# A change to a kernel

A Trainium2 kernel in Tile for eight cores. Each change is traced through the code before it is run; then its result is given, and at the end why.

## The inputs

From the reference program:

~~~python
kernel_name = 'mk_prb_d1_jaxref_r4_88d2cc'
~~~

The reference program's inputs, by name, type and shape, before any split over the cores:

~~~text
L0_attn_x: bfloat16 [16, 512, 256]
L0_attn_Wq: bfloat16 [256, 256]
L0_attn_Wk: bfloat16 [256, 256]
L0_attn_Wv: bfloat16 [256, 256]
L0_attn_Wo: bfloat16 [256, 256]
L0_attn_qn_w: bfloat16 [16]
L0_attn_kn_w: bfloat16 [16]
L0_ffn_centroids: bfloat16 [8, 256]
L0_ffn_ln_g: bfloat16 [256]
L0_ffn_ln_b: bfloat16 [256]
L0_ffn_w1: bfloat16 [8, 256, 1024]
L0_ffn_b1: bfloat16 [8, 1024]
L0_ffn_w2: bfloat16 [8, 1024, 256]
L0_ffn_b2: bfloat16 [8, 256]
~~~

## The kernel

This version passes the check below. Parts that the changes do not touch are left out, as marked.

~~~python
import numpy as np
from statistics import NormalDist
import concourse.bass as bass
import concourse.tile as tile
from concourse import mybir
F32 = mybir.dt.float32
BF16 = mybir.dt.bfloat16
I32 = mybir.dt.int32
ALU = mybir.AluOpType
ACT = mybir.ActivationFunctionType
AX = mybir.AxisListType
GROUPS = [list(range(8))]
SH8 = ("core_a", "core_b", "hbm")
ZS = 33.0
ROUNDS = 3
NS = 24
HALFWIN = 16.0
def input_shard_spec():
    return {
        "L0_ffn_w1": (SH8, None, None),
        "L0_ffn_b1": (SH8, None),
        "L0_ffn_w2": (SH8, None, None),
        "L0_ffn_b2": (SH8, None),
    }
class Plan:
    def __init__(self, nc, t0):
        self.names = {id(nc.vector): "V", id(nc.scalar): "S", id(nc.gpsimd): "G", id(nc.tensor): "T", id(nc.sync): "D"}
        self.t = dict.fromkeys("VSGTD", t0)
        self.acc = {}
        self.pools = {}
        self.order = {}
        self.live = {}
        self.done = set()
        self.lock = None
        self.table = None
    def can_alloc(self, tag):
        o, n = self.order.setdefault(tag, []), self.pools[tag][1]
        return len(o) < n or o[-n] not in self.live
    def alloc(self, tag, shape, dt, name):
        tile = self.pools[tag][0](shape, dt, name)
        o, n = self.order[tag], self.pools[tag][1]
        if len(o) >= n:
            self.acc[tile.tensor.name] = self.acc.get(o[-n], [])
        o.append(tile.tensor.name)
        self.live[tile.tensor.name] = tag
        return tile
    def free(self, tile):
        self.live.pop(tile.tensor.name)
    @staticmethod
    def span(ap):
        off = ap.offset
        if not isinstance(off, int):
            return 0, 1 << 30
        dims = [tuple(d) for d in ap.ap]
        inner = dims[1:]
        if dims[0][0] > 0:
            off %= dims[0][0]
        return off, off + sum(abs(s) * (n - 1) for s, n in inner if isinstance(s, int)) + 1
    def accesses(self, op):
        f, a, k = op
        res = []
        seq = [("out" if i == 0 else "in", v) for i, v in enumerate(a)] + list(k.items())
        for key, v in seq:
            if v is None:
                continue
            if hasattr(v, "ap") and hasattr(v, "axis"):
                v = v.ap
            if hasattr(v, "tensor") and hasattr(v, "ap"):
                lo, hi = self.span(v)
                res.append((v.tensor.name, lo, hi, key in ("out", "accum_out"), v))
        return res
    @staticmethod
    def size(ap):
        n = 1
        for _, c in list(ap.ap)[1:]:
            n *= c
        return n
    def cost(self, eng, op, acc):
        f, a, k = op
        name = f.__name__
        outs = [x[4] for x in acc if x[3]]
        n = max(self.size(x[4]) for x in acc)
        if eng == "D":
            return 0.06, 2.0
        if name == "indirect_dma_start":
            return 0.96, 2.2
        if eng == "T":
            n = self.size(outs[0])
            f32 = any(x[4].dtype == F32 for x in acc if not x[3])
            rows = list(acc[1][4].ap)[0][1]
            return 0.03 + n * 0.00083 * (4 if f32 and name == "matmul" else 1.5 if f32 else 1) * (0.5 if rows == 32 else 1), 0
        if eng == "S":
            c = 0.14 + 0.000746 * n
            fn = str(k["func"])
            tab = "g" if "elu" in fn else "e" if "Copy" not in fn else self.table
            if tab != self.table and self.table:
                c += 1.28
            return c, 0
        fast = all(x[4].dtype == BF16 and "PSUM" not in str(x[4].space) for x in acc if self.size(x[4]) > 8)
        if eng == "G":
            return 0.1 + n * 0.0011, 0
        if fast:
            return 0.07 + n * (0.0003 if name in ("tensor_scalar", "tensor_copy") else 0.00052), 0
        return 0.07 + n * 0.00104, 0
    def ready(self, eng, acc):
        t = 0.0
        for name, lo, hi, wr, _ in acc:
            for l, h, end, e, w in self.acc.get(name, ()):
                if (w or wr) and l < hi and lo < h:
                    t = max(t, end + (0.0 if e == eng == "T" else 0.13 if e == eng else 0.22))
        return t
    def issue(self, eng, op, acc, rdy):
        f, a, k = op
        c, lat = self.cost(eng, op, acc)
        s = max(self.t[eng], rdy)
        self.t[eng] = s + c
        if eng == "S":
            fn = str(k["func"])
            if "Copy" not in fn:
                self.table = "g" if "elu" in fn else "e"
        for name, lo, hi, wr, _ in acc:
            l = self.acc.get(name, [])
            if wr:
                l = [x for x in l if not (lo <= x[0] and x[1] <= hi)]
            if len(l) > 40:
                l = l[-40:]
            self.acc[name] = l + [(lo, hi, s + c + lat, eng, wr)]
        print("PL", eng, [x[0] for x in acc if x[3]][:1], round(s, 2), round(c, 2)); f(*a, **k)
        return s
    def handle(self, v):
        if v[0] == "mark":
            return True, None
        if v[0] == "wait":
            return v[1] in self.done, None
        if v[0] == "alloc":
            return (True, self.alloc(*v[1])) if self.can_alloc(v[1][0]) else (False, None)
# ... lines 137 to 142 left out
    def now(self, gen, marks=None):
        reply = None
        while True:
            try:
                v = gen.send(reply)
            except StopIteration:
                return
            reply = None
            if v[0] == "op":
                v[1][0](*v[1][1], **v[1][2])
            elif v[0] == "call":
                v[1]()
            else:
                ok, reply = self.handle(v)
                assert ok, v
                if v[0] == "mark" and marks is not None:
                    marks -= 1
                    if marks == 0:
                        return
    def run(self, seqs):
        heads = {}
        reply = {}
        seqs = {n: (g, b) for n, g, b in seqs}
        while seqs:
            best = None
            moved = True
            while moved:
                moved = False
                for n in list(seqs):
                    while n in seqs and (n not in heads or heads[n][0] not in ("op", "call")):
                        if n in heads:
                            ok, r = self.handle(heads[n])
                            if not ok:
                                break
                            reply[n] = r
                        moved = True
                        try:
                            v = seqs[n][0].send(reply.pop(n, None))
                        except StopIteration:
                            del seqs[n]
                            heads.pop(n, None)
                            break
                        if v[0] == "op":
                            acc = self.accesses(v[1])
                            eng = self.names[id(v[1][0].__self__)]
                            v = ("op", v[1], eng, acc)
                        heads[n] = v
            for n in seqs:
                v = heads[n]
                if v[0] == "op":
                    _, op, eng, acc = v
                    if eng == "S" and self.lock not in (None, n):
                        continue
                    rdy = self.ready(eng, acc)
                elif v[0] == "call":
                    eng, op, acc = v[2], v, [(x, 0, 1 << 30, False, None) for x in v[3]]
                    rdy = self.ready(eng, acc)
                else:
                    continue
                key = max(self.t[eng], rdy) - seqs[n][1]
                if best is None or key < best[0]:
                    best = (key, n, eng, op, acc, rdy)
            if best is None:
                if not seqs:
                    return
                raise RuntimeError("no sequence can go on: " + str({n: heads[n][:2] for n in seqs}))
            _, n, eng, op, acc, rdy = best
            if op[0] == "call":
                s = max(self.t[eng], rdy)
                self.t[eng] = s + op[5]
                for x in op[4]:
                    self.acc.setdefault(x, []).append((0, 1 << 30, s + op[6], eng, True))
                op[1]()
            else:
                self.issue(eng, op, acc, rdy)
            del heads[n]
def op(f, *a, **k):
    return "op", (f, a, k)
def call(f, eng, reads, writes, dur, lat):
    return "call", f, eng, reads, writes, dur, lat
MARK = ("mark",)
def wait(e):
    return "wait", e
def alloc(*a):
    return "alloc", a
def free(t):
    return "free", t
def kernel(tc, ins, outs):
    nc = tc.nc
    with nc.allow_non_contiguous_dma("small parameter loads"):
        _body(tc, nc, ins, outs)
def _body(tc, nc, ins, outs):
# ... lines 235 to 237 left out
    V, S, G, T = nc.vector, nc.scalar, nc.gpsimd, nc.tensor
# ... lines 239 to 251 left out
    def row(v):
        return np.broadcast_to(np.asarray(v, float).reshape(-1), (128, np.size(v)))
# ... lines 254 to 267 left out
    sc_all = nc.dram_tensor("sc_all", [8, 8, 1024], F32)
    h_all = nc.dram_tensor("h_all", [2, 8, 128, 1024], BF16)
    slot_d = nc.dram_tensor("slot_d", [8448, 1], I32)
    ktok_d = nc.dram_tensor("ktok_d", [8192, 8], F32)
    from contextlib import ExitStack
    with ExitStack() as es:
        P = es.enter_context(tc.sbuf_pool(name="P", bufs=1))
        W = es.enter_context(tc.sbuf_pool(name="W", bufs=2))
# ... lines 276 to 279 left out
        def ptile(shape, dt, name):
            return P.tile(shape, dt, name=name)
        def gps(shape, dt, name):
            return ps_g.tile(shape, dt, name=name, tag="g")
        def cps(shape, dt, name):
            return ps_c.tile(shape, dt, name=name, tag="c")
# ... lines 286 to 299 left out
        def C(n):
            return cst[:, offs[n][0]:offs[n][1]]
# ... lines 302 to 311 left out
        G.tensor_scalar(out=idb[:], in0=iod[:], scalar1=0.0, scalar2=None, op0=ALU.is_equal)
# ... lines 313 to 317 left out
        io256b = ptile([128, 256], BF16, "io256b")
        G.tensor_copy(out=io256b[:], in_=io256[:])
# ... lines 320 to 322 left out
        xnT = ptile([128, 8, 2, 128], BF16, "xnT")
# ... lines 324 to 328 left out
        key = ptile([128, 8, 8], F32, "key")
        kT = ptile([8, 1024], F32, "kT")
        RE = {mybir.EngineType.PE, mybir.EngineType.DVE, mybir.EngineType.Activation}
        def stats(h):
            js = slice(h * 4, h * 4 + 4)
            for j in range(h * 4, h * 4 + 4):
                yield op(V.bn_stats, out=st[:, j, :], in_=xo[:, j, :])
            for j in range(h * 4, h * 4 + 4):
                yield op(V.bn_aggr, out=mv[:, j, :], in_=st[:, j, :])
        def r12(h):
            js = slice(h * 4, h * 4 + 4)
            yield op(S.activation, out=rr[:, 2, js], in_=mv[:, js, 1], func=ACT.Ln, scale=1.0 + 1e-5, bias=eps10[:])
            yield op(S.activation, out=rr[:, 1, js], in_=rr[:, 2, js], func=ACT.Exp, scale=-0.5)
        def xnorm(b):
            for j in range(b * 4, b * 4 + 4):
                yield op(V.tensor_scalar, out=xn[:, j, :], in0=xo[:, j, :], scalar1=mean[:, j:j + 1], scalar2=rr[:, 0, j:j + 1], op0=ALU.subtract, op1=ALU.mult)
        def r1(h):
            js = slice(h * 4, h * 4 + 4)
            yield op(S.activation, out=rr[:, 3, js], in_=mv[:, js, 1], func=ACT.Ln, bias=eps5[:])
            yield op(S.activation, out=rr[:, 0, js], in_=rr[:, 3, js], func=ACT.Exp, scale=-0.5)
        def aps_(shape, dt, name):
            return ps_s.tile(shape, dt, name=name, tag="sp")
        WT = {}
        def wtr(n):
            WT[n] = ptile([128, 2, 256], BF16, "T" + n)
            wps = yield alloc("g", [128, 2, 256], BF16, "wps")
            for a in range(2):
                for k in range(2):
                    yield op(T.transpose, wps[:, k, a * 128:(a + 1) * 128], wraw[n][:, a, k * 128:(k + 1) * 128], idb[:])
            yield op(V.tensor_copy, out=WT[n][:], in_=wps[:])
            yield free(wps)
        qkf = ptile([128, 2], F32, "qkf")
        qw = ptile([128, 1], F32, "qw")
        mq = ptile([128, 2], F32, "mq")
        hsel = ptile([128, 32], BF16, "hsel")
        hexp = ptile([128, 128], BF16, "hexp")
        qh = ptile([128, 2, 1024], BF16, "qh")
        kh = ptile([128, 2, 2, 1024], BF16, "kh")
        R = {}
        def prologue(b):
            bs = slice(b * 512, b * 512 + 512)
            def evac(out, in_):
                if b == 0:
                    return op(S.activation, out=out, in_=in_, func=ACT.Copy)
                else:
                    return op(V.tensor_copy, out=out, in_=in_)
            xps = yield alloc("s", [128, 4, 2, 128], BF16, "xps2")
            for j in range(4):
                for k in range(2):
                    yield op(T.transpose, xps[:, j, k, :], xn[:, b * 4 + j, k * 128:(k + 1) * 128], idb[:])
            yield evac(xnT[:, b * 4:b * 4 + 4], xps[:])
            yield free(xps)
            plan.done.add(("xnT", b))
            yield MARK
            if b == 1:
                yield wait(("qk", 0))
            qk = W.tile([128, 4, 512], BF16, name="qk", bufs=1)
            sq = W.tile([128, 4, 512], BF16, name="sq", tag="sqrs", bufs=1)
            for ni, n in enumerate(["Wk", "Wq"]):
                qps = yield alloc("s", [128, 2, 512], F32, "qps")
                for dt in range(2):
                    for k in range(2):
                        yield op(T.matmul, qps[:, dt, :], lhsT=WT[n][:, k, dt * 128:(dt + 1) * 128], rhs=xnT[:, b * 4:b * 4 + 4, k, :], start=(k == 0), stop=(k == 1))
                yield evac(qk[:, ni * 2:ni * 2 + 2, :], qps[:])
                yield free(qps)
                yield op(V.tensor_tensor, out=sq[:, ni * 2:ni * 2 + 2, :], in0=qk[:, ni * 2:ni * 2 + 2, :], in1=qk[:, ni * 2:ni * 2 + 2, :], op=ALU.mult)
                yield MARK
            msp = yield alloc("g", [128, 512], F32, "msp")
            for i in range(4):
                yield op(T.matmul, msp[32 * i:32 * i + 32, :], lhsT=hsel[:], rhs=sq[:, i, :], start=True, stop=True)
            rl = W.tile([128, 512], F32, name="rl", bufs=1)
            yield op(S.activation, out=rl[:], in_=msp[:], func=ACT.Ln, bias=epsr[:])
            yield free(msp)
            rsq = W.tile([128, 512], BF16, name="rsq", bufs=1)
            yield op(S.activation, out=rsq[:], in_=rl[:], func=ACT.Exp, scale=-0.5)
            yield MARK
            rs = W.tile([128, 4, 512], BF16, name="rs", tag="sqrs", bufs=1)
            for ni in range(2):
                rp = yield alloc("s", [128, 2, 512], F32, "rp")
                for dt in range(2):
                    i = ni * 2 + dt
                    yield op(T.matmul, rp[:, dt, :], lhsT=hexp[32 * i:32 * i + 32, :], rhs=rsq[32 * i:32 * i + 32, :], start=True, stop=True)
                yield evac(rs[:, ni * 2:ni * 2 + 2, :], rp[:])
                yield free(rp)
                if ni == 0:
                    kn = qk[:, 0:2, :]
                    yield op(V.tensor_tensor, out=kn, in0=kn, in1=rs[:, 0:2, :], op=ALU.mult)
                    yield op(V.tensor_scalar, out=kh[:, :, 0, bs], in0=kn, scalar1=mq[:, 0:1], scalar2=None, op0=ALU.mult)
                else:
                    yield op(V.tensor_tensor, out=qh[:, :, bs], in0=qk[:, 2:4, :], in1=rs[:, 2:4, :], op=ALU.mult)
                yield MARK
            yield op(V.tensor_scalar, out=kh[:, :, 1, bs], in0=kn, scalar1=mq[:, 1:2], scalar2=None, op0=ALU.mult)
            plan.done.add(("qk", b))
        def values(b):
            yield wait(("xnT", b))
            for j in range(b * 4, b * 4 + 4, 2):
                vps = yield alloc("g", [128, 2, 256], F32, "vps")
                for i in range(2):
                    for k in range(2):
                        yield op(T.matmul, vps[:, i, :], lhsT=xnT[:, j + i, k, :], rhs=WT["Wv"][:, k, :], start=(k == 0), stop=(k == 1))
                yield op(V.tensor_copy, out=va[:, j:j + 2, :, 0:16], in_=vps[:].rearrange("p j (h d) -> p j h d", d=16))
                yield free(vps)
            plan.done.add(("v", b))
        ons = {}
        probs = {}
        def exponentials(units):
            for b, dt, pr in units:
                yield wait(("qk", b))
                for gg in range(2):
                    probs[b, dt, pr, gg] = []
                    for kt in range(4):
                        sp = yield alloc("s", [128, 2, 512], F32, "sp")
                        for g2 in range(2):
                            g = gg * 2 + g2
                            yield op(T.matmul, sp[:, g2, :], lhsT=kh[32 * g:32 * g + 32, dt, pr, b * 512 + kt * 128:b * 512 + (kt + 1) * 128], rhs=qh[32 * g:32 * g + 32, dt, b * 512:b * 512 + 512], start=True, stop=True)
                        pt = yield alloc("pt", [128, 2, 512], BF16, "pt")
                        yield op(S.activation, out=pt[:], in_=sp[:], func=ACT.Exp)
                        yield free(sp)
                        probs[b, dt, pr, gg].append(pt)
                    plan.done.add(("pt", b, dt, pr, gg))
        def averages(units):
            for b, dt, pr in units:
                yield wait(("v", b))
                if b not in ons:
                    ons[b] = W.tile([128, 4, 256], BF16, name="on")
                for gg in range(2):
                    yield wait(("pt", b, dt, pr, gg))
                    if gg == 0:
                        oacc = yield alloc("o", [128, 4, 4, 17], F32, "oacc")
                    pts = probs[b, dt, pr, gg]
                    for g in (2 * gg, 2 * gg + 1):
                        hd = dt * 8 + 2 * g + pr
                        for qt in range(4):
                            for kt in range(4):
                                yield op(T.matmul, oacc[:, qt, g, :], lhsT=pts[kt][:, g % 2, qt * 128:(qt + 1) * 128], rhs=va[:, b * 4 + kt, hd, :], start=(kt == 0), stop=(kt == 3))
                    for pt in pts:
                        yield free(pt)
                rc = W.tile([128, 4, 4], F32, name="rc")
                yield op(V.reciprocal, out=rc[:], in_=oacc[:, :, :, 16])
                yield op(V.tensor_tensor, out=ons[b][:].rearrange("p q (d g r e) -> p q d g r e", d=2, g=4, r=2)[:, :, dt, :, pr, :], in0=oacc[:, :, :, 0:16], in1=rc[:].unsqueeze(3).to_broadcast([128, 4, 4, 16]), op=ALU.mult)
                yield free(oacc)
                if (dt, pr) == (1, 1):
                    plan.done.add(("on", b))
        def epilogue(b):
            yield wait(("on", b))
            yield wait("xx")
            for qt in range(4):
                j = b * 4 + qt
                tps = yield alloc("g", [128, 2, 128], BF16, "tps")
                for k in range(2):
                    yield op(T.transpose, tps[:, k, :], ons[b][:, qt, k * 128:(k + 1) * 128], idb[:])
                oT = W.tile([128, 2, 128], BF16, name="oT")
                yield op(V.tensor_copy, out=oT[:], in_=tps[:])
                yield free(tps)
                aps = yield alloc("g", [128, 256], F32, "aps")
                for k in range(2):
                    yield op(T.matmul, aps[:], lhsT=oT[:, k, :], rhs=WT["Wo"][:, k, :], start=(k == 0), stop=(k == 1))
                yield op(V.tensor_tensor, out=xx[:, j, :], in0=aps[:], in1=xx[:, j, :], op=ALU.add)
                yield free(aps)
                yield MARK
            plan.done.add(("ep", b))
        trib = ptile([128, 128], BF16, "trib")
        G.tensor_copy(out=trib[:], in_=C("tri"))
# ... lines 492 to 499 left out
        nc.sync.dma_start(out=b1[:], in_=ins["L0_ffn_b1"][0, :].rearrange("(k p) -> p k", p=128))
        b2 = ptile([128, 256], BF16, "b2")
        nc.sync.dma_start(out=b2[:], in_=ins["L0_ffn_b2"][0, :].partition_broadcast(128))
        w1 = ptile([128, 2, 1024], BF16, "w1")
        nc.sync.dma_start(out=w1[:], in_=ins["L0_ffn_w1"][0, :, :].rearrange("(k p) f -> p k f", p=128))
        w2 = ptile([128, 8, 256], BF16, "w2")
        nc.sync.dma_start(out=w2[:], in_=ins["L0_ffn_w2"][0, :, :].rearrange("(k p) f -> p k f", p=128))
        tie_t = ptile([128, 2, 256], F32, "tie_t")
        nc.sync.dma_start(out=tie_t[:].rearrange("p a b -> p (a b)"), in_=tie_d[:, :])
        G.tensor_copy(out=hsel[:], in_=C("hsel"))
        G.tensor_copy(out=hexp[:], in_=C("hexp"))
        xx = ptile([128, 8, 256], F32, "xx")
        K = ptile([128, 8, 64], F32, "K")
        plan = Plan(nc, 25.5)
        plan.pools = {"g": (gps, 2), "c": (cps, 1), "s": (aps_, 2), "o": (lambda s, d, n: ps_o.tile(s, d, name=n), 1), "pt": (lambda s, d, n: W.tile(s, d, name=n, bufs=10), 10)}
        D = ptile([128, 16, 64], F32, "D")
# ... lines 516 to 523 left out
        G.tensor_copy(out=th0[:], in_=C("th0"))
# ... lines 525 to 530 left out
        G.tensor_copy(out=pl[:, :, 0], in_=C("cols")[:, 2:3].to_broadcast([128, 8]))
# ... lines 532 to 535 left out
        G.tensor_copy(out=lngf[:], in_=lng[:])
        G.tensor_copy(out=lnbf[:], in_=lnb[:])
        G.tensor_copy(out=b1f[:], in_=b1[:])
# ... lines 539 to 543 left out
        hinT = ptile([128, 2, 8, 128], BF16, "hinT")
        hT = ptile([128, 8, 1024], BF16, "hT")
        hrow = ptile([128, 8, 256], BF16, "hrow")
        ids = {}
        vp = V.partition_id()
        def gather(i0, i1):
            for i in range(i0, i1):
                yield op(G.indirect_dma_start, out=xg[:, i, :], out_offset=None, in_=x2, in_offset=bass.IndirectOffsetOnAxis(ap=ids[i], axis=0))
# ... lines 552 to 554 left out
        def select():
            th = th0
            for rnd in range(ROUNDS):
                cnt = cnts[rnd]
                prev = D[:, 0, :]
                for e in range(7):
                    al = W.tile([128, 64], F32, name="al", bufs=3)
                    yield op(V.scalar_tensor_tensor, out=al[:], in0=K[:, e, :], scalar=th[:, e:e + 1], in1=prev, op0=ALU.is_lt, op1=ALU.mult, accum_out=cnt[:, e + 1:e + 2])
                    prev = al[:]
                sc2 = W.tile([128, 2, 7], F32, name="sc2")
# ... lines 565 to 571 left out
                if rnd < ROUNDS - 1:
                    th = W.tile([128, 7], F32, name="th")
# ... lines 574 to 584 left out
            rows = ptile([128, 8], F32, "rows")
# ... lines 586 to 588 left out
            yield op(T.matmul, offp[:, 0:8], lhsT=C("tri"), rhs=rows[:], start=True, stop=True)
            yield op(T.matmul, offp[:, 8:16], lhsT=C("ones"), rhs=rows[:], start=True, stop=True)
            offs_t = ptile([128, 16], F32, "offs_t")
            yield op(V.tensor_copy, out=offs_t[:], in_=offp[:, 0:16])
            R["offs_t"] = offs_t
            plan.done.add("offs")
            oo = ptile([128, 2], F32, "oo")
            yield op(V.tensor_scalar, out=oo[:, 0:1], in0=offs_t[:, bass.ds(vp, 1)], scalar1=-2048.0, scalar2=None, op0=ALU.add)
            yield op(V.tensor_tensor, out=own[:], in0=own[:], in1=C("c64"), op=ALU.mult)
            mo = ptile([128, NS], F32, "mo")
            for k in range(NS // 8):
                yield op(V.max, out=mo[:, 8 * k:8 * k + 8], in_=own[:])
                if k < NS // 8 - 1:
                    own2 = W.tile([128, 64], F32, name="own2")
                    yield op(V.match_replace, out=own2[:], in_to_replace=mo[:, 8 * k:8 * k + 8], in_values=own[:], imm_value=0.0)
                    own = own2
            vo = ptile([128, NS], F32, "vo")
            yield op(V.tensor_scalar, out=vo[:], in0=mo[:], scalar1=0.5, scalar2=None, op0=ALU.is_ge)
            osc = ptile([128, NS], F32, "osc")
            yield op(V.scalar_tensor_tensor, out=osc[:], in0=C("ions"), scalar=oo[:, 0:1], in1=vo[:], op0=ALU.add, op1=ALU.mult)
            posi = ptile([128, NS], I32, "posi")
            yield op(V.tensor_scalar, out=posi[:], in0=osc[:], scalar1=2048.0, scalar2=None, op0=ALU.add)
            yield op(V.tensor_scalar, out=posi[:], in0=posi[:], scalar1=127, scalar2=None, op0=ALU.bitwise_and)
            lof = ptile([128, NS], F32, "lof")
            yield op(V.tensor_scalar, out=lof[:], in0=posi[:], scalar1=1.0, scalar2=None, op0=ALU.add)
            hif = ptile([128, NS], F32, "hif")
            yield op(V.scalar_tensor_tensor, out=hif[:], in0=osc[:], scalar=2049.0, in1=lof[:], op0=ALU.add, op1=ALU.subtract)
            co = ptile([128, NS], F32, "co")
            yield op(V.tensor_scalar, out=co[:], in0=mo[:], scalar1=-1.0, scalar2=64.0, op0=ALU.mult, op1=ALU.add)
            oh8 = ptile([128, NS, 8], BF16, "oh8")
            yield op(V.tensor_tensor, out=oh8[:], in0=hif[:].unsqueeze(2).to_broadcast([128, NS, 8]), in1=C("iota8h").unsqueeze(1).to_broadcast([128, NS, 8]), op=ALU.is_equal)
            rhs = ptile([128, NS, 16], BF16, "rhs")
            yield op(V.tensor_scalar, out=rhs[:, :, 0:8], in0=oh8[:], scalar1=C("cols")[:, 2:3], scalar2=None, op0=ALU.mult)
            yield op(V.tensor_tensor, out=rhs[:, :, 8:16], in0=oh8[:], in1=co[:].unsqueeze(2).to_broadcast([128, NS, 8]), op=ALU.mult)
            ohl = ptile([128, NS, 128], BF16, "ohl")
            for c in range(NS):
                yield op(V.tensor_scalar, out=ohl[:, c, :], in0=io256b[:, 0:128], scalar1=lof[:, c:c + 1], scalar2=None, op0=ALU.is_equal)
            yield MARK
            lp = yield alloc("g", [128, 16], F32, "lp")
            for c in range(NS):
                yield op(T.matmul, lp[:], lhsT=ohl[:, c, :], rhs=rhs[:, c, :], start=(c == 0), stop=(c == NS - 1))
            lps = ptile([128, 16], F32, "lps")
            yield op(V.tensor_copy, out=lps[:], in_=lp[:])
            yield free(lp)
            tokf = ptile([128, 8], F32, "tokf")
            yield op(V.scalar_tensor_tensor, out=tokf[:], in0=lps[:, 0:8], scalar=64.0, in1=lps[:, 8:16], op0=ALU.mult, op1=ALU.add)
            toki = ptile([128, 7], I32, "toki")
            yield op(V.tensor_copy, out=toki[:], in_=tokf[:, 0:7])
            ids.update({i: toki[:, i:i + 1] for i in range(7)})
            yield from gather(0, 4)
            plan.done.add("x03")
            U = ptile([128, 7, 64], F32, "U")
            yield op(V.tensor_tensor, out=U[:], in0=D[:, 1:14:2, :], in1=D[:, 2:15:2, :], op=ALU.subtract)
# ... lines 642 to 645 left out
            m8 = ptile([128, 8], F32, "m8")
            yield op(V.max, out=m8[:], in_=amb[:])
            val8 = ptile([128, 8], F32, "val8")
            yield op(V.tensor_scalar, out=val8[:], in0=m8[:], scalar1=0.5, scalar2=0.0, op0=ALU.is_ge, op1=ALU.add, accum_out=namb[:])
            yield MARK
            yield op(T.matmul, offp[:, 16:17], lhsT=C("tri"), rhs=namb[:], start=True, stop=True)
            dv = ptile([128, 8], F32, "dv")
            yield op(V.tensor_copy, out=namb[:], in_=offp[:, 16:17])
# ... lines 654 to 657 left out
            for i in range(8):
                yield op(V.tensor_scalar, out=OHc[:, i, :], in0=io256b[:], scalar1=dv[:, i:i + 1], scalar2=None, op0=ALU.is_equal)
            yield MARK
            pcp = yield alloc("c", [128, 2, 3], F32, "pcp")
# ... lines 662 to 685 left out
        def resolve():
# ... lines 687 to 691 left out
            for e in range(7):
# ... lines 693 to 696 left out
                GT = W.tile([128, 2, 256], BF16, name="GT", bufs=3)
# ... lines 698 to 724 left out
            for t in range(2):
                oh7 = W.tile([128, 128], BF16, name="oh7")
# ... lines 727 to 744 left out
        def rows_definite():
            yield wait("offs")
            offs_t = R["offs_t"]
            M = ptile([128, 8, 64], F32, "M")
# ... lines 749 to 770 left out
        def rows_candidates():
            yield wait("rd")
            yield wait("x7")
            offs_t, pre, sel, cdi = (R[n] for n in ("offs_t", "pre", "sel", "cdi"))
            bc = ptile([128, 8], F32, "bc")
# ... lines 776 to 788 left out
        def prep(i0, i1):
            n = i1 - i0
            yield wait({0: "x03", 4: "x46", 7: "x7"}[i0])
            for i in range(i0, i1):
                yield op(V.bn_stats, out=st2[:, i, :], in_=xg[:, i, :])
                yield op(V.bn_aggr, out=mv2[:, i, :], in_=st2[:, i, :])
            vv = rr2[:, 1, i0:i1]
            yield op(V.tensor_scalar, out=vv, in0=mv2[:, i0:i1, 1], scalar1=1.0 + 1e-5, scalar2=1e-10, op0=ALU.mult, op1=ALU.add)
            yi = W.tile([128, 4], I32, name="yi")
            yield op(V.tensor_scalar, out=yi[:, 0:n], in0=vv.bitcast(I32), scalar1=1, scalar2=None, op0=ALU.logical_shift_right)
            yield op(V.tensor_scalar, out=yi[:, 0:n], in0=yi[:, 0:n], scalar1=-1.0, scalar2=float(0x5F3759DF), op0=ALU.mult, op1=ALU.add)
            y = yi[:].bitcast(F32)[:, 0:n]
            for step in range(3):
                yt = W.tile([128, 4], F32, name="yt")
# ... lines 803 to 805 left out
                y2 = rr2[:, 0, i0:i1] if step == 2 else W.tile([128, 4], F32, name="y2")[:, 0:n]
                yield op(V.tensor_tensor, out=y2, in0=yt[:, 0:n], in1=y, op=ALU.mult)
                y = y2
            for i in range(i0, i1):
                yield op(V.tensor_scalar, out=hn[:, i, :], in0=xg[:, i, :], scalar1=mv2[:, i, 0:1], scalar2=rr2[:, 0, i:i + 1], op0=ALU.subtract, op1=ALU.mult)
            yield MARK
            for k in range(2):
                hps = yield alloc("g", [128, n, 128], BF16, "hps")
                for i in range(i0, i1):
                    yield op(T.transpose, hps[:, i - i0, :], hn[:, i, k * 128:(k + 1) * 128], idb[:])
                yield op(V.tensor_scalar, out=hinT[:, k, i0:i1], in0=hps[:], scalar1=lngf[:, k:k + 1], scalar2=lnbf[:, k:k + 1], op0=ALU.mult, op1=ALU.add)
                yield free(hps)
            plan.done.add(("in", i0))
        def ffn1(i0, i1):
            yield wait(("in", i0))
            for f in range(8):
                fps = yield alloc("g", [128, (i1 - i0) * 128], F32, "fps")
                for k in range(2):
                    yield op(T.matmul, fps[:], lhsT=w1[:, k, f * 128:(f + 1) * 128], rhs=hinT[:, k, i0:i1, :].rearrange("p a b -> p (a b)"), start=(k == 0), stop=(k == 1))
                yield op(S.activation, out=hT[:, f, i0 * 128:i1 * 128], in_=fps[:], func=ACT.Gelu_apprx_tanh, bias=b1f[:, f:f + 1])
                yield free(fps)
            plan.done.add(("hT", i0))
        def ffn2(i0, i1):
            yield wait(("hT", i0))
            for i in range(i0, i1):
                ops = yield alloc("g", [128, 256], F32, "ops")
                for f in range(8):
                    yield op(T.matmul, ops[:], lhsT=hT[:, f, i * 128:(i + 1) * 128], rhs=w2[:, f, :], start=(f == 0), stop=(f == 7))
                yield op(V.tensor_tensor, out=hrow[:, i, :], in0=ops[:], in1=b2[:], op=ALU.add)
                yield free(ops)
        def ret(t):
            with tc.collective(replica_groups=GROUPS, shared_outs=[h_all[t]], sems=1) as cc:
                (recv,) = cc.sems
                inc = cc.remote_dma_broadcast_einops(h_all[t], hrow[:, t * 4:t * 4 + 4, :].rearrange("p j d -> p (j d)"), remote_sem=recv, repeat="R p f -> S R p f")
                cc.wait_inc(recv, inc, acquire=[h_all[t]])
        def start():
            cg = ptile([8, 256], F32, "cg")
            csum = ptile([8, 2], F32, "csum")
            yield op(V.scalar_tensor_tensor, out=cg[:], in0=cen[:], scalar=1.0, in1=g8[:], op0=ALU.mult, op1=ALU.mult, accum_out=csum[:, 0:1])
            yield op(V.tensor_scalar, out=csum[:, 0:1], in0=csum[:, 0:1], scalar1=-1.0 / 256, scalar2=None, op0=ALU.mult)
            yield op(V.tensor_scalar, out=cg[:], in0=cg[:], scalar1=csum[:, 0:1], scalar2=None, op0=ALU.add)
            c3 = ptile([8, 3, 256], BF16, "c3")
# ... lines 848 to 860 left out
            yield op(V.tensor_scalar, out=qw[:], in0=qkf[:, 0:1], scalar1=qkf[:, 1:2], scalar2=0.25, op0=ALU.mult, op1=ALU.mult)
            yield op(V.tensor_scalar, out=mq[:], in0=C("cols")[:, 0:2], scalar1=qw[:], scalar2=None, op0=ALU.mult)
            yield from stats(1)
            yield from r12(0)
            yield from r12(1)
            for h in range(2):
                xps = yield alloc("g", [128, 4, 2, 128], BF16, "xps")
                for j in range(4):
                    for k in range(2):
# ... lines 870 to 904 left out
        def share_keys():
            with tc.collective(replica_groups=GROUPS, shared_outs=[sc_all[:, :, :]], sems=1) as cc:
                (recv,) = cc.sems
                inc = cc.remote_dma_broadcast_einops(sc_all[:, :, :], kT[:], remote_sem=recv, repeat="R p f -> S R p f")
                cc.wait_inc(recv, inc, acquire=[sc_all[:, :, :]])
            for r in range(8):
                eng = nc.sync
                eng.dma_start(out=K[r * 16:(r + 1) * 16], in_=sc_all[r].rearrange("e (n c) -> n e c", c=64))
# ... lines 913 to 916 left out
        def share_out(b):
            with tc.collective(replica_groups=GROUPS, shared_outs=[every[b][:]], sems=1) as cc:
                (recv,) = cc.sems
                inc = cc.remote_dma_broadcast_einops(every[b][:], fo[:, b * 4:b * 4 + 4, :].rearrange("p j d -> p (j d)"), remote_sem=recv, repeat="R p f -> S p R f")
                cc.wait_inc(recv, inc, acquire=[every[b][:]])
        def finish():
            yield wait("ridx")
            yield wait("ret")
            ridx = R["ridx"]
            for b in range(2):
                for j in range(b * 4, b * 4 + 4):
                    yield op(G.indirect_dma_start, out=hb[:, j, :], out_offset=None, in_=h_all[:, :, :, :].rearrange("g r p (j d) -> (g r p j) d", d=256), in_offset=bass.IndirectOffsetOnAxis(ap=ridx[:, j:j + 1], axis=0))
            for b in range(2):
                yield wait(("ep", b))
                for j in range(b * 4, b * 4 + 4):
                    yield op(V.tensor_tensor, out=fo[:, j, :], in0=xx[:, j, :], in1=hb[:, j, :], op=ALU.add)
                yield call(lambda: share_out(b), "G", [fo.tensor.name], [every[b].tensor.name], 1.0, 6.0)
                for hh in range(4):
                    yield op(nc.sync.dma_start, out=o2[b][:, hh * 2:hh * 2 + 2], in_=every[b][:, hh * 2:hh * 2 + 2, :])
        def first_inputs():
            yield from rest0
        def candidate_rows():
            ka = ptile([128, 64, 8], F32, "ka")
            yield op(G.tensor_copy, out=ka[:], in_=K[:].rearrange("p e c -> p c e"))
            yield op(nc.sync.dma_start, out=ktok_d[:, :].rearrange("(p c) e -> p c e", p=128), in_=ka[:])
            plan.done.add("ktok")
        def second_inputs():
            yield from r1(1)
            yield from xnorm(1)
            plan.done.add("xn1")
            yield from prologue(1)
        def value_tiles():
            yield from wtr("Wv")
            yield from values(0)
            yield from values(1)
            yield from wtr("Wo")
        def sums():
            yield wait("xn1")
            for j in range(8):
                yield op(G.tensor_tensor, out=xx[:, j, :], in0=xn[:, j, :], in1=xo[:, j, :], op=ALU.add)
            plan.done.add("xx")
        def choice():
            yield from select()
            yield from resolve()
        def rows():
            yield from rows_definite()
            yield from rows_candidates()
            plan.done.add("ridx")
        def experts_in():
            for i0, i1 in ((0, 4), (4, 7), (7, 8)):
                yield from prep(i0, i1)
        def experts():
            yield wait(("in", 7))
            yield "lock", "experts"
            for i0, i1 in ((0, 4), (4, 7), (7, 8)):
                yield from ffn1(i0, i1)
            yield "lock", None
        def experts_out():
            for i0, i1 in ((0, 4), (4, 7), (7, 8)):
                yield from ffn2(i0, i1)
                if i0 == 0:
                    yield call(lambda: ret(0), "G", [hrow.tensor.name], ["h_all"], 1.0, 8.0)
            yield call(lambda: ret(1), "G", [hrow.tensor.name], ["h_all"], 1.0, 8.0)
            plan.done.add("ret")
        units = [(b, dt, pr) for b in range(2) for dt in range(2) for pr in range(2)]
        with tc.manual_schedule(engines={mybir.EngineType.PE, mybir.EngineType.DVE, mybir.EngineType.Activation}):
            s0 = start()
            plan.now(s0, 1)
            plan.now(stats(0))
            plan.now(r1(0))
            plan.now(xnorm(0))
            plan.now(wtr("Wk"))
            plan.now(wtr("Wq"))
            rest0 = prologue(0)
            plan.now(rest0, 1)
            plan.now(s0, 1)
            plan.now(rest0, 1)
            plan.now(s0, 1)
            plan.now(rest0, 1)
            plan.now(s0, 1)
            plan.acc[K.tensor.name] = [(0, 1 << 30, 33.0, "D", True)]
            plan.run([("choice", choice(), 0.3), ("first", first_inputs(), 0.3), ("exp", exponentials(units), 0.2), ("avg", averages(units), 0.0),
                      ("second", second_inputs(), 0.1), ("values", value_tiles(), 0.05), ("sums", sums(), -0.2), ("ktok", candidate_rows(), 0.0),
                      ("rows", rows(), 0.0), ("in", experts_in(), 0.2), ("experts", experts(), 0.4), ("out", experts_out(), 0.3),
                      ("ep0", epilogue(0), 0.0), ("ep1", epilogue(1), 0.1), ("finish", finish(), 0.1)])
~~~

## The check

Each version is built for the chip and then run in the instruction-level simulator with its race detector on. The run must end, and the outputs must be finite and agree with the reference within bounds. A version can fail by a data race, a semaphore race, a deadlock, NaN or inf, wrong values, a read of memory that it has not written, or a refusal by the build. The simulator fills memory that was never written with NaN and refuses most reads of bytes that still belong to an earlier tile. Tile gives a tile its slot at its first write; tiles of one tag take their slots in the order in which the code first writes them, while other ready work may be reordered; a deadlock over slots is found when the kernel is built. The race detector takes semaphore waits and drains, with what follows from them, as order. Queue order serves between TensorE's matmuls and transposes, except in the row-tile case below; on another engine it does not order a compute instruction's write after an earlier compute instruction's read, whatever the distance. It also counts as data races, when nothing orders them, two engines on one PSUM bank and 32-partition quadrant, reads included; two matmuls from different row tiles of one tiling mode into one bank and quadrant; and two Pool instructions in which different Q7 cores both read or both write the same 16 partitions, the cores being counted from each operand's start partition. A wait on an engine's compute instruction covers its earlier compute instructions. Most reads of SBUF or PSUM bytes last written under another tensor's name are refused, padding included.

## Change 1, to the kernel above

~~~diff
--- before.py
+++ after.py
@@ -88,7 +88,9 @@
             n = self.size(outs[0])
             f32 = any(x[4].dtype == F32 for x in acc if not x[3])
             rows = list(acc[1][4].ap)[0][1]
-            return 0.03 + n * 0.00083 * (4 if f32 and name == "matmul" else 1.5 if f32 else 1) * (0.5 if rows == 32 else 1), 0
+            if n >= 256 and not f32 and any(x[0].startswith(("hinT", "hT")) for x in acc):
+                return 0.02 + n * 0.0005, 0
+            return 0.013 + n * 0.00083 * (4 if f32 and name == "matmul" else 1.5 if f32 else 1) * (0.5 if rows == 32 else 1), 0
         if eng == "S":
             c = 0.14 + 0.000746 * n
             fn = str(k["func"])
@@ -98,7 +100,9 @@
             return c, 0
         fast = all(x[4].dtype == BF16 and "PSUM" not in str(x[4].space) for x in acc if self.size(x[4]) > 8)
         if eng == "G":
-            return 0.1 + n * 0.0011, 0
+            return 0.1 + n * (0.0022 if name == "tensor_tensor" else 0.0018), 0
+        if name == "scalar_tensor_tensor":
+            return 0.135 + n * 0.00104, 0
         if fast:
             return 0.07 + n * (0.0003 if name in ("tensor_scalar", "tensor_copy") else 0.00052), 0
         return 0.07 + n * 0.00104, 0
@@ -199,7 +203,10 @@
                     rdy = self.ready(eng, acc)
                 else:
                     continue
-                key = max(self.t[eng], rdy) - seqs[n][1]
+                bonus = seqs[n][1]
+                if isinstance(bonus, dict):
+                    bonus = bonus.get(eng, 0.0)
+                key = max(self.t[eng], rdy) - bonus
                 if best is None or key < best[0]:
                     best = (key, n, eng, op, acc, rdy)
             if best is None:
@@ -372,26 +379,38 @@
                     return op(S.activation, out=out, in_=in_, func=ACT.Copy)
                 else:
                     return op(V.tensor_copy, out=out, in_=in_)
-            xps = yield alloc("s", [128, 4, 2, 128], BF16, "xps2")
+            if b == 0:
+                xps = yield alloc("s", [128, 4, 2, 128], BF16, "xps2")
+            else:
+                xps = yield alloc("g", [128, 4, 2, 128], BF16, "xps2")
             for j in range(4):
                 for k in range(2):
                     yield op(T.transpose, xps[:, j, k, :], xn[:, b * 4 + j, k * 128:(k + 1) * 128], idb[:])
             yield evac(xnT[:, b * 4:b * 4 + 4], xps[:])
+            plan.done.add(("xnT", b))
             yield free(xps)
-            plan.done.add(("xnT", b))
             yield MARK
             if b == 1:
                 yield wait(("qk", 0))
             qk = W.tile([128, 4, 512], BF16, name="qk", bufs=1)
-            sq = W.tile([128, 4, 512], BF16, name="sq", tag="sqrs", bufs=1)
+            sq = W.tile([128, 4, 512], BF16, name="sq", bufs=1)
+            m = 2 if b == 0 else 1
             for ni, n in enumerate(["Wk", "Wq"]):
-                qps = yield alloc("s", [128, 2, 512], F32, "qps")
-                for dt in range(2):
-                    for k in range(2):
-                        yield op(T.matmul, qps[:, dt, :], lhsT=WT[n][:, k, dt * 128:(dt + 1) * 128], rhs=xnT[:, b * 4:b * 4 + 4, k, :], start=(k == 0), stop=(k == 1))
-                yield evac(qk[:, ni * 2:ni * 2 + 2, :], qps[:])
-                yield free(qps)
-                yield op(V.tensor_tensor, out=sq[:, ni * 2:ni * 2 + 2, :], in0=qk[:, ni * 2:ni * 2 + 2, :], in1=qk[:, ni * 2:ni * 2 + 2, :], op=ALU.mult)
+                for d0 in range(0, 2, m):
+                    i0 = ni * 2 + d0
+                    if b == 0:
+                        qps = yield alloc("s", [128, 2, 512], F32, "qps")
+                    else:
+                        qps = yield alloc("g", [128, 1, 512], F32, "qps")
+                    for dt in range(d0, d0 + m):
+                        for k in range(2):
+                            yield op(T.matmul, qps[:, dt - d0, :], lhsT=WT[n][:, k, dt * 128:(dt + 1) * 128], rhs=xnT[:, b * 4:b * 4 + 4, k, :], start=(k == 0), stop=(k == 1))
+                    yield evac(qk[:, i0:i0 + m, :], qps[:])
+                    yield free(qps)
+                if b == 0:
+                    yield op(V.tensor_tensor, out=sq[:, ni * 2:ni * 2 + 2, :], in0=qk[:, ni * 2:ni * 2 + 2, :], in1=qk[:, ni * 2:ni * 2 + 2, :], op=ALU.mult)
+                else:
+                    yield op(G.tensor_tensor, out=sq[:, ni * 2:ni * 2 + 2, :], in0=qk[:, ni * 2:ni * 2 + 2, :], in1=qk[:, ni * 2:ni * 2 + 2, :], op=ALU.mult)
                 yield MARK
             msp = yield alloc("g", [128, 512], F32, "msp")
             for i in range(4):
@@ -402,22 +421,31 @@
             rsq = W.tile([128, 512], BF16, name="rsq", bufs=1)
             yield op(S.activation, out=rsq[:], in_=rl[:], func=ACT.Exp, scale=-0.5)
             yield MARK
-            rs = W.tile([128, 4, 512], BF16, name="rs", tag="sqrs", bufs=1)
+            kn = qk[:, 0:2, :]
             for ni in range(2):
-                rp = yield alloc("s", [128, 2, 512], F32, "rp")
-                for dt in range(2):
-                    i = ni * 2 + dt
-                    yield op(T.matmul, rp[:, dt, :], lhsT=hexp[32 * i:32 * i + 32, :], rhs=rsq[32 * i:32 * i + 32, :], start=True, stop=True)
-                yield evac(rs[:, ni * 2:ni * 2 + 2, :], rp[:])
-                yield free(rp)
-                if ni == 0:
-                    kn = qk[:, 0:2, :]
-                    yield op(V.tensor_tensor, out=kn, in0=kn, in1=rs[:, 0:2, :], op=ALU.mult)
+                for d0 in range(0, 2, m):
+                    i0 = ni * 2 + d0
+                    if b == 0:
+                        rp = yield alloc("s", [128, 2, 512], F32, "rp")
+                    else:
+                        rp = yield alloc("g", [128, 1, 512], F32, "rp")
+                    for dt in range(d0, d0 + m):
+                        i = ni * 2 + dt
+                        yield op(T.matmul, rp[:, dt - d0, :], lhsT=hexp[32 * i:32 * i + 32, :], rhs=rsq[32 * i:32 * i + 32, :], start=True, stop=True)
+                    if ni == 0:
+                        yield op(V.tensor_tensor, out=qk[:, i0:i0 + m, :], in0=qk[:, i0:i0 + m, :], in1=rp[:], op=ALU.mult)
+                    else:
+                        yield op(V.tensor_tensor, out=qh[:, d0:d0 + m, bs], in0=qk[:, i0:i0 + m, :], in1=rp[:], op=ALU.mult)
+                    yield free(rp)
+                if ni == 0 and b == 0:
                     yield op(V.tensor_scalar, out=kh[:, :, 0, bs], in0=kn, scalar1=mq[:, 0:1], scalar2=None, op0=ALU.mult)
-                else:
-                    yield op(V.tensor_tensor, out=qh[:, :, bs], in0=qk[:, 2:4, :], in1=rs[:, 2:4, :], op=ALU.mult)
+                if ni == 0 and b == 1:
+                    yield op(G.tensor_scalar, out=kh[:, :, 0, bs], in0=kn, scalar1=mq[:, 0:1], scalar2=None, op0=ALU.mult)
                 yield MARK
-            yield op(V.tensor_scalar, out=kh[:, :, 1, bs], in0=kn, scalar1=mq[:, 1:2], scalar2=None, op0=ALU.mult)
+            if b == 0:
+                yield op(V.tensor_scalar, out=kh[:, :, 1, bs], in0=kn, scalar1=mq[:, 1:2], scalar2=None, op0=ALU.mult)
+            else:
+                yield op(G.tensor_scalar, out=kh[:, :, 1, bs], in0=kn, scalar1=mq[:, 1:2], scalar2=None, op0=ALU.mult)
             plan.done.add(("qk", b))
         def values(b):
             yield wait(("xnT", b))
@@ -472,6 +500,7 @@
         def epilogue(b):
             yield wait(("on", b))
             yield wait("xx")
+            yield wait("Wo")
             for qt in range(4):
                 j = b * 4 + qt
                 tps = yield alloc("g", [128, 2, 128], BF16, "tps")
@@ -621,8 +650,10 @@
             yield op(V.tensor_scalar, out=rhs[:, :, 0:8], in0=oh8[:], scalar1=C("cols")[:, 2:3], scalar2=None, op0=ALU.mult)
             yield op(V.tensor_tensor, out=rhs[:, :, 8:16], in0=oh8[:], in1=co[:].unsqueeze(2).to_broadcast([128, NS, 8]), op=ALU.mult)
             ohl = ptile([128, NS, 128], BF16, "ohl")
-            for c in range(NS):
-                yield op(V.tensor_scalar, out=ohl[:, c, :], in0=io256b[:, 0:128], scalar1=lof[:, c:c + 1], scalar2=None, op0=ALU.is_equal)
+            lob = ptile([128, NS], BF16, "lob")
+            yield op(V.tensor_copy, out=lob[:], in_=lof[:])
+            for c in range(0, NS, NS // 2):
+                yield op(V.tensor_tensor, out=ohl[:, c:c + NS // 2, :], in0=io256b[:, 0:128].unsqueeze(1).to_broadcast([128, NS // 2, 128]), in1=lob[:, c:c + NS // 2].unsqueeze(2).to_broadcast([128, NS // 2, 128]), op=ALU.is_equal)
             yield MARK
             lp = yield alloc("g", [128, 16], F32, "lp")
             for c in range(NS):
@@ -827,12 +858,12 @@
             plan.done.add(("hT", i0))
         def ffn2(i0, i1):
             yield wait(("hT", i0))
+            ops = yield alloc("c", [128, 2, 256], F32, "ops")
             for i in range(i0, i1):
-                ops = yield alloc("g", [128, 256], F32, "ops")
                 for f in range(8):
-                    yield op(T.matmul, ops[:], lhsT=hT[:, f, i * 128:(i + 1) * 128], rhs=w2[:, f, :], start=(f == 0), stop=(f == 7))
-                yield op(V.tensor_tensor, out=hrow[:, i, :], in0=ops[:], in1=b2[:], op=ALU.add)
-                yield free(ops)
+                    yield op(T.matmul, ops[:, i % 2, :], lhsT=hT[:, f, i * 128:(i + 1) * 128], rhs=w2[:, f, :], start=(f == 0), stop=(f == 7))
+                yield op(V.tensor_tensor, out=hrow[:, i, :], in0=ops[:, i % 2, :], in1=b2[:], op=ALU.add)
+            yield free(ops)
         def ret(t):
             with tc.collective(replica_groups=GROUPS, shared_outs=[h_all[t]], sems=1) as cc:
                 (recv,) = cc.sems
@@ -950,6 +981,7 @@
             yield from values(0)
             yield from values(1)
             yield from wtr("Wo")
+            plan.done.add("Wo")
         def sums():
             yield wait("xn1")
             for j in range(8):
@@ -995,7 +1027,7 @@
             plan.now(rest0, 1)
             plan.now(s0, 1)
             plan.acc[K.tensor.name] = [(0, 1 << 30, 33.0, "D", True)]
-            plan.run([("choice", choice(), 0.3), ("first", first_inputs(), 0.3), ("exp", exponentials(units), 0.2), ("avg", averages(units), 0.0),
-                      ("second", second_inputs(), 0.1), ("values", value_tiles(), 0.05), ("sums", sums(), -0.2), ("ktok", candidate_rows(), 0.0),
-                      ("rows", rows(), 0.0), ("in", experts_in(), 0.2), ("experts", experts(), 0.4), ("out", experts_out(), 0.3),
-                      ("ep0", epilogue(0), 0.0), ("ep1", epilogue(1), 0.1), ("finish", finish(), 0.1)])
+            plan.run([("choice", choice(), 0.5), ("first", first_inputs(), 0.4), ("exp", exponentials(units), 0.3), ("avg", averages(units), {"T": -0.1, "V": 0.35}),
+                      ("second", second_inputs(), 0.2), ("values", value_tiles(), 0.2), ("sums", sums(), -0.3), ("ktok", candidate_rows(), 0.0),
+                      ("rows", rows(), 0.1), ("in", experts_in(), 0.25), ("experts", experts(), 0.5), ("out", experts_out(), 0.4),
+                      ("ep0", epilogue(0), -0.2), ("ep1", epilogue(1), 0.2), ("finish", finish(), 0.1)])
~~~

### Trace

1. The hunks, in order.
 - `cost`, T branch: new constants, and a special price for matmuls whose operand name begins with `hinT` or `hT`.
 - `cost`, G branch and a new `scalar_tensor_tensor` line: prices only.
 - `run`: the bonus may be a dict keyed by engine letter.
 - `prologue`, first part: for b=1 `xps` and `qps` come from tag "g" instead of "s", `qps` as `[128, 1, 512]`; `sq` loses the tag `sqrs`; b=1 squares move to G.
 - `prologue`, second part: `rs` is gone and V multiplies straight from PSUM `rp`; b=1 `rp` uses "g"; b=1 `kh` writes move to G.
 - `epilogue` and `value_tiles`: a wait for, and a setting of, "Wo".
 - `select`: 24 compares into `ohl` become two `tensor_tensor`, with a new tile `lob`.
 - `ffn2`: `ops` becomes one "c" tile `[128, 2, 256]` for a group of rows.
 - `plan.run`: new bonuses.

2. Prices. `acc[1][4]` is still the first input. `x[0].startswith((...))` acts on `v.tensor.name`, a string. Neither price reaches an operand; both shift only the emission order. Semaphores come from Tile's own access tracking, so a shifted order is no race by itself. What it can break is Python state read before it is set. The new order makes `WT["Wo"]` a candidate: `wtr("Wo")` runs in "values", and `epilogue` reads it. `yield wait("Wo")` precedes that read, and `plan.done.add("Wo")` follows `yield from wtr("Wo")`. Is there a cycle? "values" needs ("xnT",1), from "second", which needs ("qk",0) only after it has set xnT. Nothing there waits for an epilogue.

3. Bonus. For "avg", `bonus.get(eng, 0.0)` is asked with "T" or "V". The printed lines use `seqs[n][1]` only in this key. `seqs[n][0]` is still the generator.

4. Marks in `prologue(0)`. With m=2, `range(0, 2, 2)` makes one trip per `ni`: i0=0, then i0=2. The marks still fall after xnT, after Wk and after Wq, so the three `plan.now(rest0, 1)` calls stop where they did. Moving `plan.done.add(("xnT", b))` before the `free` leaves it after the issued `evac`, since the generator resumes only once the op is issued.

5. PSUM sizes for b=1. `xps` is 4·2·128·2 = 2048 bytes, one bank. `qps` and `rp` are 512·4 = 2048 bytes, one bank. The "g" tag already carries `[128, 512]` F32, so its slots do not grow. With m=1, `qps[:, dt - d0, :]` has index 0 on both trips; i0 runs 0,1,2,3 and `qk[:, i0:i0+1, :]` matches the shape `[128, 1, 512]`. All four columns of `qk` are written before G reads a pair.

6. Can different row tiles meet in one bank through `rp`? The lhsT is `hexp[32 * i:32 * i + 32, :]`, so i picks the row tile and all four quadrants are written. For b=0, i=0 and i=1 go to indices 0 and 1, two banks of the "s" tile. For b=1, i=0..3 each get a "g" tile of their own. With two slots, i=0 and i=2 may share a bank, but i=2 can start only after V has read `rp` of i=0, which itself waited for that matmul. The release wait orders them. Later full-height users of that slot wait on the same V read.

7. Operand rules for the new multiplies. V takes `qk` from SBUF and `rp[:]` from PSUM. The Trainium skill's PSUM page allows at most one tensor input from PSUM, which holds. The output goes to SBUF in bf16, so the four-byte PSUM write rule is not touched. In place, `out` and `in0` are the same pattern element for element. Dropping the bf16 copy `rs` does not make the values coarser.

8. G operations for b=1. The page forbids GpSimd any PSUM operand. `sq`, `qk`, `kh` and `mq` are all SBUF, so the new instructions are legal. Start partitions are all 0, so each Q7 core keeps its own 16 partitions. Is V's in-place write of `qk[:, 0:2]` ordered after G's read for `sq`? G's result feeds the `msp` matmuls, then Ln, Exp, the `rp` matmul and V's multiply; the chain of data waits covers it. G's later reads of `kn` have no writer after them, and `kh` reaches the matmuls through tracked dependencies.

9. The slot of `sq`, bufs=1. The b=1 tile is first written by G after `wait(("qk", 0))`, when all readers of the b=0 tile have been emitted. G is not under the manual schedule, yet the release depends only on the four b=0 `msp` matmuls, which need nothing from b=1. No cycle. The space is the former `sqrs` 4 KiB; `rs` had shared it.

10. "g" occupancy in the plan. `can_alloc` tests `o[-2]`. Each new holder in `prologue(1)` frees its tile after T and V work and takes no second one while holding. `msp` alone waits for S, which the experts' lock could block, and `ffn1` itself needs "g". That would require the lock to be set while `msp` of b=1 is held. The lock comes only after ("in", 7), behind selection, resolve and gathers, while "second" has work from the outset with bonus 0.2. Such an order is implausible, though exact times cannot be formed here. It is a small residue.

11. `ohl`. `lob` is copied whole from `lof` before use. Values are `(posi & 127) + 1`, 1 to 128, all exact in bf16; `io256b` was already bf16. The trips are c=0 and c=12, each `[128, 12, 128]`, covering all 24 planes. The two zero-step broadcasts use the form already used for `oh8`. Both inputs start at partition 0, so the Vector engine's quadrant hang does not arise. Growth is 48 bytes before padding.

12. `ffn2`. `ops` is 2·256·4 = 2048 bytes, one bank of "c". Rows 0..3 use halves 0,1,0,1; rows 4,5,6 use 0,1,0; row 7 uses half 1. Only halves already written are read. While V reads half 0 for row 0, matmuls for row 1 write half 1 of the same bank: a PSUM conflict? The span model in `ready` sees no overlap, but that affects only order. Tile tracks same-bank pairs of two engines within one tensor and puts a wait there, so the pair is serialized.

13. Does `start=(f == 0)` on row 1 destroy row 0? By the PSUM page it clears written-bits over the whole bank, not data. Row 0's group has reached f=7 by then, and its V read comes earlier in emission. Row 2 restarts half 0 with its own `start`, overwriting. No two groups are open together.

14. Can "c" hang? `ffn2` takes it after ("hT", i0), holds it through T and V work, and frees it after the loop. While holding it, it waits for no other sequence. Other users such as `pcp` have their frees in lines left out (parts of `select`, `resolve` and the row sequences), so it cannot be confirmed that the last one frees its tile. The printed lines show no permanent holder.

15. Weighing. The riskiest new access is the row 1 matmul beside V's read of row 0 in one bank of `ops`; bank-level tracking within a tensor closes it. Next come the row tiles of `rp`, closed by the slot release. The residue is a plan deadlock over "c" or over "g" under the lock, neither shown by the printed lines. The forecast is a pass.

Verdict before the run: it passes the check (chance of passing: 82 in 100).

### Result

The version passed the check.

## Why change 1 passed

A near version read memory that it had not written, or went out of bounds:

~~~text
concourse.bass_interp.WorkerFailure: Worker process crashed during simulation: 1 (exit code 1), 2 (exit code 1), 3 (exit code 1), 4 (exit code 1), 5 (exit code 1), 6 (exit code 1), 7 (exit code 1), 8 (exit code 1)
Worker 1 raised RuntimeError: Attempt to read data for sbuf tensor TWo_1068 (id: 174) accessed memory that's uninitialized
(The other workers' errors are in this exception's `raised`, and on stderr.)
~~~

From that version to this one (the hunks that bear on the fault; 2 others are left out):

~~~diff
--- before.py
+++ after.py
@@ -498,4 +501,5 @@
             yield wait(("on", b))
             yield wait("xx")
+            yield wait("Wo")
             for qt in range(4):
                 j = b * 4 + qt
@@ -978,4 +982,5 @@
             yield from values(1)
             yield from wtr("Wo")
+            plan.done.add("Wo")
         def sums():
             yield wait("xn1")
@@ -1023,6 +1028,6 @@
             plan.now(s0, 1)
             plan.acc[K.tensor.name] = [(0, 1 << 30, 33.0, "D", True)]
-            plan.run([("choice", choice(), 0.4), ("first", first_inputs(), 0.4), ("exp", exponentials(units), 0.3), ("avg", averages(units), 0.3),
-                      ("second", second_inputs(), 0.1), ("values", value_tiles(), 0.15), ("sums", sums(), -0.3), ("ktok", candidate_rows(), 0.0),
-                      ("rows", rows(), 0.0), ("in", experts_in(), 0.1), ("experts", experts(), 0.5), ("out", experts_out(), 0.4),
-                      ("ep0", epilogue(0), 0.0), ("ep1", epilogue(1), 0.2), ("finish", finish(), 0.1)])
+            plan.run([("choice", choice(), 0.5), ("first", first_inputs(), 0.4), ("exp", exponentials(units), 0.3), ("avg", averages(units), {"T": -0.1, "V": 0.35}),
+                      ("second", second_inputs(), 0.2), ("values", value_tiles(), 0.2), ("sums", sums(), -0.3), ("ktok", candidate_rows(), 0.0),
+                      ("rows", rows(), 0.1), ("in", experts_in(), 0.25), ("experts", experts(), 0.5), ("out", experts_out(), 0.4),
+                      ("ep0", epilogue(0), -0.2), ("ep1", epilogue(1), 0.2), ("finish", finish(), 0.1)])
~~~

The weakest place is `WT["Wo"]`. `wtr` puts the tile in the dictionary as its first statement, `WT[n] = ptile([128, 2, 256], BF16, "T" + n)`, and only later yields the `V.tensor_copy` that fills it. `run` picks among ready sequences by predicted time and bonus, so an epilogue could be emitted between the two. Its matmul with `rhs=WT["Wo"][:, k, :]` would then stand before the write in program order. Tile would see no earlier writer to depend on, and the price model's `ready` finds no access either, so nothing holds it back.

The change closes this: `yield wait("Wo")` precedes the loop of `epilogue`, and `plan.done.add("Wo")` runs only after `yield from wtr("Wo")` has resumed past the issued copy.

The near version lacks both lines, and its message names `TWo_1068` as uninitialized in SBUF: the tile existed and was read unwritten. Its bonuses also differ, which can move the order, but only the wait rules out that read in every order. The rule comes from the code (emission order is the program) and from the message. The only flags that "values" waits for are ("xnT", b), and `epilogue` holds no "g" tile at its new wait, so that wait closes no cycle.

The shared `ops` bank is kept right by Tile's serializing of two engines on one bank within a tensor.

On a chip. No chip run of this version is shown, and a pass in the simulator leaves that open.

The trace in hindsight. The forecast was right. Step 2 decided it: it found the unset-state risk and both lines that close it. Its remark that a shifted order breaks "Python state read before it is set" was too narrow: `WT[n]` is set before the copy is issued, so unwritten SBUF bytes are at stake as well, as the message shows.

Step 15 ranked the `ops` bank first; the near version's run points to `Wo` instead.

Step 5 is false in "All four columns of `qk` are written before G reads a pair": for ni=0, G's square is emitted after columns 0 and 1 only, before the matmuls for columns 2 and 3. This is harmless, since it reads only that pair.

Step 12 is right that the span model in `ready` sees no overlap, since `span` gives the `ops` halves as separate; that is only the planner's view, and the step's conclusion rests on Tile's tracking.

Step 10 rested on a guess about timing and step 14 on left-out frees; the result settles both for this build's order.

To carry over. When a change moves prices or priorities in a planner that emits interleaved generators, check every tile passed between sequences through a dictionary: the reader must wait for a flag set after the filling write is issued, not merely for the entry to exist.
